# A change to a kernel

A Trainium2 kernel in raw Bass. Each change is traced through the code before it is run; then its result is given, and at the end why.

## The inputs

From the reference program:

~~~python
kernel_name = 'mk_perceiver_d2_seqx_r4_3e1d93'
~~~

The reference program's inputs, by name, type and shape:

~~~text
x: float32 [2, 64, 1024]
ctx_4096: float32 [2, 1024, 1024]
L0_xattn_x1_scale: float32 [1]
L0_xattn_x1_zp: float32 [1]
L0_xattn_x2_scale: float32 [1]
L0_xattn_x2_zp: float32 [1]
L0_attn_W_in: float32 [4096, 1024]
L0_attn_conv_w: float32 [2048, 4]
L0_attn_conv_b: float32 [2048]
L0_attn_Wx: float32 [96, 2048]
L0_attn_dt_ln_w: float32 [64]
L0_attn_b_ln_w: float32 [16]
L0_attn_c_ln_w: float32 [16]
L0_attn_Wdt: float32 [2048, 64]
L0_attn_dt_bias: float32 [2048]
L0_attn_A: float32 [2048, 16]
L0_attn_D_param: float32 [2048]
L0_attn_W_out: float32 [1024, 2048]
L0_ffn_W_base: float32 [1024, 1024]
L0_ffn_b_base: float32 [1024]
L0_ffn_W_router: float32 [8, 1024]
L0_ffn_A: float32 [8, 16, 1024]
L0_ffn_B: float32 [8, 1024, 16]
L1_xattn_Wq: float32 [1024, 1024]
L1_xattn_bq: float32 [1024]
L1_xattn_Wk: float32 [1024, 1024]
L1_xattn_bk: float32 [1024]
L1_attn_Wq: float32 [1024, 1024]
L1_attn_Wk: float32 [1024, 256]
L1_attn_Wv: float32 [1024, 256]
L1_attn_Wo: float32 [1024, 1024]
L1_ffn_up: float32 [16, 64, 256]
L1_ffn_down: float32 [16, 256, 64]
L1_ffn_perm: int32 [1024]
~~~

## The kernel

This version passes the check below. Parts that the changes do not touch are left out, as marked.

~~~python
from contextlib import ExitStack
import concourse.bass as bass
from concourse import mybir
ALU = mybir.AluOpType
ACT = mybir.ActivationFunctionType
AX = mybir.AxisListType.X
F32 = mybir.dt.float32
BF16 = mybir.dt.bfloat16
F32R = mybir.dt.float32r
I32 = mybir.dt.int32
U8 = mybir.dt.uint8
P = 128
B, L = 2, 64
D = 1024
KT = D // P
UK = 4
UN = 512
UNIT = UK * UN
SPARE = 2
SLOTS = 7
LN_EPS = 1e-5
DI = 2048
DT = DI // P
NS = 16
R = 64
CK = 4
NB = 2 * DI // UN
SSM = R + 2 * NS
RMS_EPS = 1e-6
GD = UN // P
NG = DT // GD
HN = NS // 2
STEPS = 2 * DT
SUMS = 6
DIRECT = 1
DVE_TIMES_C = (5, 11, 18, 24)
STATES = 4
Z_AT = (2, 6)
DU_AT = (4, 10, 16)
GATE_AT = (8, 13, 19, 30)
GATE_TILE_AT = (2, 4, 6, 8, 10, 12, 14, 16, 18, 20, 21, 22, 24, 25, 26, 27)
GATE_HALF = 2
NE, RANK = 8, 16
LORA_SCALE = 2.0
XSCALE = 1.0 / 32.0
H, HKV, DH = 32, 8, 32
GQ = H // HKV
ASCALE = float(DH) ** -0.5
MH, MD, MM = 16, 64, 256
QMID = 128.0
# ... lines 51 to 64 left out
def perceiver(nc, dram, out):
    units = unit_list()
    first = {}
# ... lines 68 to 71 left out
    with ExitStack() as stack:
        def sb(name, shape, dtype=F32):
            return stack.enter_context(nc.sbuf_tensor(name, shape, dtype))
        def sem(name):
            return stack.enter_context(nc.semaphore(name))
# ... lines 77 to 79 left out
        hT = sb("hT", [P, KT, P])
        ident = sb("ident", [P, P])
        small = sb("small", [P, 640])
        with nc.sbuf_tensor("arena_halves", [P, 24576], F32R) as arena_r:
            pass
        arena = sb("arena", [P, 24576])
        with nc.sbuf_tensor("rounded", [P, 4 * DI], F32R) as rounded:
            pass
        plain = sb("plain", [P, 4 * DI])
        split = sb("split", [P, 2, KT, P], F32R)
        psum = stack.enter_context(nc.psum_tensor("psum", [P, 8, 512], F32))
        def carve(tile, start, *dims):
            size = 1
            for d in dims:
                size *= d
            ap = tile[:, start:start + size]
            if len(dims) == 2:
                ap = ap.rearrange("p (a b) -> p a b", a=dims[0])
            if len(dims) == 3:
                ap = ap.rearrange("p (a b c) -> p a b c", a=dims[0], b=dims[1])
            return ap
# ... lines 101 to 145 left out
        codes_junk = carve(arena, 9216, D)
        ctx_code = arena[:, 13408:13408 + UNIT // 2].bitcast(U8).rearrange("p (s n) -> p s n", s=2)
        q1_code = arena[:, 14432:14432 + D // 4].bitcast(U8)
        uT = arena[:, 0:DT * B * (L + 3)].rearrange("p (k b t) -> p k b t", k=DT, b=B)
        zbuf = carve(arena, 0, NG, UN)
        uc = carve(arena, 2144, DT, P)
        delta = carve(arena, 4192, DT, P)
        sg = carve(arena, 6240, DT, P)
        cwide = carve(arena, 8288, NS * P)
        dA = carve(arena, 10336, 3, HN * P)
        state = [plain[:, 3 * HN * P:4 * HN * P]] + [carve(arena, 13408 + HN * P * i, HN * P) for i in range(STATES - 1)]
        cdiag = carve(arena, 23296, NS, L)
        ident2 = carve(arena, 24320, L)
        proj = carve(arena, 16480, 3, UN)
        tanh = carve(arena, 18016, 2, UN)
        wxT = carve(arena, 19040, DT, SSM)
        wdtT = carve(arena, 20576, DI)
        a_par = carve(arena, 22624, DT, NS)
        ssm = carve(arena, 22880, SSM)
        rms_junk = carve(arena, 22976, R)
        dtT = carve(arena, 23040, P)
        half_ones = carve(arena, 23168, P)
        bdiag = plain[:, 0:NS * L].rearrange("p (n t) -> p n t", n=NS)
        du = plain[:, NS * L:NS * L + DI]
        sg_high = carve(arena_r, 4192 - UN, DT, P)
        sg_low = carve(arena_r, 6240, DT, P)
        unit_halves = [ap.rearrange("p (a k n) -> p a k n", a=2, k=UK) for ap in (
            rounded[:, 2 * UNIT:4 * UNIT], rounded[:, 0:2 * UNIT], arena_r[:, 11392:11392 + 2 * UNIT])]
        w_ar = carve(arena, 0, KT, NE * RANK + NE)
        lora_b = carve(arena, 1088, D)
        bk = carve(arena, 19040, D)
        b_base = arena[0:1, 20576:20576 + D]
        ones_row = arena[0:1, 2112:2112 + P]
        bq = carve(arena, 21600, D)
        lora_g = carve(arena, 23296, NE, RANK)
        lora_gT = carve(arena, 23424, P)
        above = carve(arena, 23552, NE, NE)
        ties = carve(arena, 23616, NE, NE)
        ring_more = carve(arena, 7168, UNIT)
        ring_spare = carve(arena, 11392, SPARE, UNIT)
        xq = carve(arena, 0, D)
        xq_split = carve(arena_r, 4096, 2, KT * P).rearrange("p a (k t) -> p a k t", k=KT)
        xk = carve(arena, 2048, D)
        xkT = carve(arena, 3072, KT, P)
        prob = carve(arena, 4096, D)
        probT = carve(arena, 5120, KT, P)
        junk = carve(arena, 1024, D)
        rope_c = carve(arena, 0, D)
        rope_s = carve(arena, 1024, D)
        qrot = carve(arena, 2048, D)
        krot = carve(arena, 3072, HKV * DH)
        krep = carve(arena, 3328, HKV, GQ, DH)
        aqT = carve(arena, 4352, KT, P)
# ... lines 199 to 227 left out
        const_ready = sem("const_ready")
        stats_ready = sem("stats_ready")
        var_ready = sem("var_ready")
        rstd_ready = sem("rstd_ready")
        h_ready = sem("h_ready")
        hT_psum = sem("hT_psum")
        hT_lo = sem("hT_lo")
        hT_hi = sem("hT_hi")
        hs_high = sem("hs_high")
        hs_low = sem("hs_low")
        hT_sum = sem("hT_sum")
        x_ready = sem("x_ready")
        dve_step = sem("dve_step")
        act_step = sem("act_step")
        scales_ready = sem("scales_ready")
        ctx_scaled = sem("ctx_scaled")
        q1_ready = sem("q1_ready")
        qneg_ready = sem("qneg_ready")
        q_step = sem("q_step")
        q_summed = sem("q_summed")
        x_offset = sem("x_offset")
        q1_psum = sem("q1_psum")
        q1T_ready = sem("q1T_ready")
        q_done = sem("q_done")
        edge_zero = sem("edge_zero")
        conv_halved = sem("conv_halved")
        first_tap = sem("first_tap")
        proj_psum = sem("proj_psum")
        proj_sb = sem("proj_sb")
        projT_psum = sem("projT_psum")
        projT_read = sem("projT_read")
        conv_half = sem("conv_half")
        tanh_ready = sem("tanh_ready")
        gated = sem("gated")
        ssm_psum = sem("ssm_psum")
        ssm_sum = sem("ssm_sum")
        ssm_inv = sem("ssm_inv")
        ssm_normed = sem("ssm_normed")
        dtT_psum = sem("dtT_psum")
        dtT_ready = sem("dtT_ready")
        z_psum = sem("z_psum")
        z_abs = sem("z_abs")
        z_exp = sem("z_exp")
        softlog = sem("softlog")
        delta_ready = sem("delta_ready")
        du_ready = sem("du_ready")
        duT_psum = sem("duT_psum")
        du_copied = sem("du_copied")
        bdiag_ready = sem("bdiag_ready")
# ... lines 277 to 347 left out
        g_hi = sem("g_hi")
        up_psum = sem("up_psum")
        hidden_ready = sem("hidden_ready")
        down_psum = sem("down_psum")
        o_high = sem("o_high")
        o_low = sem("o_low")
        placed = sem("placed")
        y_ready = sem("y_ready")
        last_use = [(ctx_scaled, n + 1 + n // 7) for n in range(8)]
        middle = 0
        split_units = []
        split_done = []
        def uses(*signals, split=False):
            nonlocal middle
            for signal in signals:
                if signal is None:
                    middle += 1
                    signal = (unit_used, middle)
                if split:
                    split_units.append(len(last_use))
                    split_done.append(signal)
                    signal = (unit_low, len(split_done))
                last_use.append(signal)
        for j in range(NB):
            uses(None, (proj_psum, j + 1))
        uses(None, None)
        uses(None, None)
        for nh in range(2):
            uses(None, (y_psum, nh + 1), split=True)
        uses(None, None, None, None, split=True)
        uses(None, (xq_psum, 1), None, (xq_psum, 2), split=True)
        uses(None, None, (xk_psum, 1), (xk_psum, 2), split=True)
        for signal in (score_psum, xatt_psum):
            for pair in range(2):
                uses(None)
                last_use.append(last_use[-1])
            uses((signal, 1), (signal, 1), (signal, 2), (signal, 2))
        uses(None, (kv_psum, 1), split=True)
        uses(None, (aq_psum, 1), None, (aq_psum, 2), split=True)
        uses(None, None, (ao_psum, 1), (ao_psum, 2), split=True)
        more = first["x_wq"] + 1
        spare = range(first["ctx_again"], first["ctx_again"] + SPARE)
        before_spare = split_done[sum(n < spare[0] for n in split_units) - 1]
        turns = []
        slot_of = []
        for n in range(len(units)):
            if n in spare:
                slot_of.append(SLOTS + 1 + spare.index(n))
            else:
                turns.append(n % SLOTS if n < more else SLOTS if n == more else turns[-SLOTS - 1])
                slot_of.append(turns[-1])
        def place(n):
            if slot_of[n] > SLOTS:
                return ring_spare[:, slot_of[n] - SLOTS - 1, :]
            return ring_more if slot_of[n] == SLOTS else ring[:, slot_of[n], :]
        def before(n):
            return max(m for m in range(n) if slot_of[m] == slot_of[n])
        def slot(n):
            return place(n).rearrange("p (k n) -> p k n", k=UK)
        def arrived(eng, n):
            if n in spare:
                eng.wait_ge(unit_in[SLOTS + 1], 16 * SPARE)
            else:
                eng.wait_ge(unit_in[slot_of[n]], 16 * slot_of[:n + 1].count(slot_of[n]))
        def code_parts(n):
            return (slice(0, UNIT // 2), slice(UNIT // 2, UNIT)) if n == 7 else (slice(0, UNIT),)
        def proj_bank(j):
            return j % 3 if j <= NG else 4
        def turn_bank(j):
            return 3 + j % 2 if j < NG else 5
        def z_bank(g):
            return 6 + g if g < 2 else 5
        def input_bank(s, b):
            return 2 * (s % 2) + b
        def rows_of(b):
            return slice(L * b, L * b + L)
        def wide(ap, count):
            n = ap.shape[1]
            return ap.rearrange("p (u n) -> p u n", u=1).to_broadcast([P, count, n])
        def along(ap, count):
            n = ap.shape[1]
            return ap.rearrange("p (n u) -> p n u", u=1).to_broadcast([P, n, count])
# ... lines 430 to 456 left out
        def _(pool):
# ... lines 458 to 465 left out
            def rstd_of(n):
                pool.wait_ge(var_ready, n + 1)
                pool.tensor_tensor(rstd, var_eps, minus_half[:, 0:1], ALU.pow).then_inc(rstd_ready, 1)
# ... lines 469 to 475 left out
            def q(ins):
                q_steps[0] += 1
                ins.then_inc(q_step, 1)
                pool.wait_ge(q_step, q_steps[0])
# ... lines 480 to 494 left out
            def time_by_u(g):
                pool.wait_ge(delta_ready, g + 1)
                v = slice(GD * g, GD * g + GD)
                pool.tensor_tensor(zbuf[:, g, :].rearrange("p (k t) -> p k t", k=GD), delta[:, v, :], uc[:, v, :],
                                   ALU.mult).then_inc(du_ready, 1)
            def states(s):
                return state[s % STATES].rearrange("p (b q) -> p b q", b=B)
            products = 0
            for s in range(STEPS - DIRECT):
                if s in DVE_TIMES_C:
                    pool.wait_ge(dve_prod, DVE_TIMES_C.index(s) + 1)
                else:
                    pool.wait_ge(scan_done, s + 1)
                    if s < 2:
# ... lines 509 to 533 left out
            for r in range(GQ):
                pool.wait_ge(hmax_ready, r + 1)
                v = aprob[:, r, :, :]
                pool.tensor_tensor(v, v, along(hmax[:, r, :], L), ALU.subtract).then_inc(as_ready, 1)
            rstd_of(5)
        @block.scalar
        def _(act):
            steps = [0]
            def step(ins):
                steps[0] += 1
                ins.then_inc(act_step, 1)
                act.wait_ge(act_step, steps[0])
            act.dma_start(quant, dram["quant"].to_broadcast([P, 4])).then_inc(quant_in, 16)
            act.dma_start(tri, dram["tri"]).then_inc(tri_in, 16)
            act.wait_ge(const_ready, 3)
            step(act.activation(const_warm, const_warm, ACT.Identity))
            act.wait_ge(scales_ready, 1)
            for n in range(8):
                if n == 2:
                    act.wait_ge(q1_ready, 1)
                    act.activation(codes_junk, h[:, :], ACT.Copy, accum_out=q_sum).then_inc(q_summed, 1)
                arrived(act, n)
                if n >= 2:
                    act.wait_ge(ctx_coded, n - 1)
                for cols in code_parts(n):
                    act.activation(ctx_code[:, n % 2, cols], ring[:, slot_of[n], cols], ACT.Identity, bias=quant[:, 3:4],
                                   scale=qrec[:, 1:2]).then_inc(ctx_scaled, 1)
            def left_high(turned, count):
                for half in range(2):
                    act.wait_ge(turned, count + half - 1)
                    v = slice(4 * half, 4 * half + 4)
                    act.activation(split[:, 0, v, :], psum[:, 6 + half, :], ACT.Copy).then_inc(hs_high, 1)
            act.wait_ge(hT_psum, 1)
            act.activation(hT[:, 0:4, :], psum[:, 6, :], ACT.Copy).then_inc(hT_lo, 1)
            def proj_copy(j):
                act.wait_ge(proj_psum, j + 1)
                if j >= 3:
                    act.wait_ge(projT_psum, j - 2)
                act.activation(proj[:, j % 3, :], psum[:, proj_bank(j), :], ACT.Copy).then_inc(proj_sb, 1)
            def half_tanh(n):
                act.wait_ge(conv_half, n + 1)
                if n >= 2:
                    act.wait_ge(gated, n - 1)
                v = uc[:, GD * n:GD * n + GD, :].rearrange("p k t -> p (k t)")
                act.activation(tanh[:, n % 2, :], v, ACT.Tanh).then_inc(tanh_ready, 1)
            def gate_tanh(q):
                act.wait_ge(projT_psum, NG + q + 1)
                act.wait_ge(gated, NG + q - 1)
                act.activation(tanh[:, q % 2, :], psum[:, turn_bank(NG + q), :], ACT.Tanh, scale=0.5).then_inc(tanh_ready, 1)
            def softplus_exp(g):
                act.wait_ge(z_psum, g + 1)
                v = delta[:, GD * g:GD * g + GD, :]
                act.activation(v, psum[:, z_bank(g), :].rearrange("p (k t) -> p k t", k=GD), ACT.Abs).then_inc(z_abs, 1)
                act.wait_ge(z_abs, g + 1)
                act.activation(v, v, ACT.Exp, scale=-1.0).then_inc(z_exp, 1)
            def softplus_log(g):
                act.wait_ge(z_exp, g + 1)
                v = delta[:, GD * g:GD * g + GD, :]
                act.activation(v, v, ACT.Ln, bias=1.0).then_inc(softlog, 1)
            def du_copy(g):
                act.wait_ge(duT_psum, g + 1)
                act.activation(du[:, UN * g:UN * g + UN], psum[:, 5, :], ACT.Copy).then_inc(du_copied, 1)
            def c_copy(c):
                act.wait_ge(c_psum, 2)
                act.activation(cwide[:, UN * c:UN * c + UN], psum[:, c, :], ACT.Copy).then_inc(c_ready, 1)
            def last_tap(g):
                act.wait_ge(projT_read, g + 1)
                for k in range(GD * g, GD * g + GD):
                    last = act.activation(uc[:, k, :].rearrange("p (b t) -> p b t", b=B), uT[:, k, :, CK - 1:], ACT.Identity,
                                          bias=conv_b[:, k:k + 1], scale=conv_w[:, k, CK - 1:CK])
                last.then_inc(first_tap, 1)
            for j in range(3):
                proj_copy(j)
                last_tap(j)
                if j:
                    half_tanh(j - 1)
            proj_copy(3)
            half_tanh(2)
            half_tanh(3)
            proj_copy(4)
            act.wait_ge(dtT_psum, 1)
            act.wait_ge(const_ready, 5)
            act.activation(dtT[0:R, :], psum[0:R, 5, 128:256], ACT.Copy).then_inc(dtT_ready, 1)
            act.preload_act_table_set("natural_log_exp_and_others")
            def decay(s, between=None):
                k = s // 2
                act.wait_ge(delta_ready, k // GD + 1)
                if s == 0:
                    act.wait_ge(edge_zero, 1)
                if s >= 3:
                    act.wait_ge(scan_done, s - 2)
                for n in range(HN):
                    if n == HN // 2 and between:
                        between()
                    to = dA[:, s % 3, :].rearrange("p (b n t) -> p b n t", b=B, n=HN)[:, :, n, 1:]
                    of = delta[:, k, :].rearrange("p (b t) -> p b t", b=B)[:, :, 1:]
                    state_no = HN * (s % 2) + n
                    last = act.activation(to, of, ACT.Exp, scale=a_par[:, k, state_no:state_no + 1])
# ... lines 632 to 641 left out
            def gated_high(g):
                act.wait_ge(yg_ready, g + 1)
                v = slice(GD * g, GD * g + GD)
                act.activation(sg_high[:, v, :], sg[:, v, :], ACT.Copy).then_inc(sg_high_ready, 1)
            def high(m):
                arrived(act, split_units[m])
                if m >= 3:
                    act.wait_ge(*split_done[m - 3])
                if m % 3 == 2 and split_units[m - 3] < spare[0] < split_units[m]:
                    act.wait_ge(*last_use[spare[-1]])
                act.activation(unit_halves[m % 3][:, 0, :, :], slot(split_units[m]), ACT.Copy).then_inc(unit_high, 1)
            for s in range(3, STEPS):
                decay(s)
# ... lines 655 to 667 left out
                if s == 26:
                    act.wait_ge(du_copied, NG)
                    act.dma_start(lora_b, dram["lora_b"]).then_inc(rank_in, 16)
                    act.dma_start(w_ar, dram["w_ar"]).then_inc(rank_in, 16)
# ... lines 672 to 685 left out
            for half in range(2):
                act.wait_ge(hs_low, half + 1)
                act.activation(hT[:, 4 * half:4 * half + 4, :], psum[:, 6 + half, :], ACT.Copy).then_inc(hT_sum, 1)
            high(7)
            high(8)
            act.wait_ge(top_ready, 1)
            act.activation(gate, logit, ACT.Exp, bias=top).then_inc(exp_ready, 1)
            act.wait_ge(gT_psum, 1)
            act.activation(lora_gT, psum[:, 3, 0:P], ACT.Copy).then_inc(gT_ready, 1)
            high(9)
            high(10)
# ... lines 697 to 699 left out
            def query_high(half):
                act.wait_ge(xqT_psum, half + 1)
                act.activation(xq_split[:, 0, 4 * half:4 * half + 4, :], psum[:, 4 + half, :], ACT.Copy).then_inc(xs_high, 1)
            query_high(0)
            high(13)
# ... lines 705 to 707 left out
            act.wait_ge(xk_psum, 1)
            act.activation(xk[:, 0:UN], psum[:, 2, :], ACT.Copy).then_inc(xk_lo, 1)
            act.wait_ge(xkT_psum, 1)
            act.activation(xkT[:, 0:4, :], psum[:, 6, :], ACT.Copy).then_inc(xkT_lo, 1)
            act.wait_ge(sbias_ready, 1)
            for nh in range(2):
                act.activation(prob[:, nh * UN:nh * UN + UN], psum[:, nh, :], ACT.Exp, bias=sbias, scale=XSCALE,
                               accum_out=ssum2[:, nh:nh + 1]).then_inc(prob_ready, 1)
            act.wait_ge(probT_psum, 1)
            act.activation(probT[:, 0:4, :], psum[:, 4, :], ACT.Copy).then_inc(probT_lo, 1)
            high(16)
            left_high(hT_psum, 8)
# ... lines 720 to 727 left out
            for b in range(B):
                rows = slice(L * b, L * b + L)
                to = vdup[rows, b, :].rearrange("p (h d) -> p h d", h=HKV)
                act.activation(to[:, :, 0:DH], psum[rows, 0, 256:512].rearrange("p (h d) -> p h d", h=HKV),
                               ACT.Copy).then_inc(v_ready, 1)
            high(21)
            for n in range(2):
                act.wait_ge(akT_psum, n + 1)
                act.activation(akT[:, 4 * n:4 * n + 4, :], psum[:, 4 + n, :], ACT.Copy).then_inc(akT_ready, 1)
            for n in range(2):
                high(22 + n)
                act.wait_ge(aqT_psum, n + 1)
                act.activation(aqT[:, 4 * n:4 * n + 4, :], psum[:, 6 - 2 * n, :], ACT.Copy).then_inc(aqT_ready, 1)
            for r in range(GQ):
                act.wait_ge(as_ready, r + 1)
                act.activation(aprob[:, r, :, :], aprob[:, r, :, :], ACT.Exp).then_inc(ap_ready, 1)
                if r % 2:
                    act.wait_ge(apT_psum, r)
                    act.activation(aprobT[:, 4 * r - 4:4 * r, :], psum[:, 3 + r, :], ACT.Copy).then_inc(apT_even, 1)
            high(24)
            left_high(attnT_psum, 2)
            high(25)
            left_high(hT_psum, 10)
            act.wait_ge(g_psum, 1)
            act.activation(picked[:, 0:UN], psum[:, 4, :], ACT.Copy).then_inc(picked_lo, 1)
            act.wait_ge(gT_turned, 1)
            act.activation(gT[:, 0:4, :], psum[:, 6, :], ACT.Copy).then_inc(g_lo, 1)
            for q in range(4):
                for r in range(2):
# ... lines 757 to 760 left out
            act.wait_ge(down_psum, 1)
            act.activation(split[:, 0, 0:4, :], psum[:, 0, :], ACT.Copy).then_inc(o_high, 1)
        @block.tensor
        def _(pe):
            def transpose4(bank, tile, first_col, signal):
                for k in range(4):
                    c = first_col + P * k
                    last = pe.transpose(psum[:, bank, P * k:P * k + P], tile[:, c:c + P], ident[:, :])
                last.then_inc(signal, 1)
# ... lines 770 to 805 left out
            def left_half(a, k):
                return split[:, a, k, :]
            def transpose_h(n):
                for half in range(2):
                    pe.wait_ge(h_ready, 2 * n + half + 1)
                    transpose4(6 + half, h, UN * half, hT_psum)
            transpose_h(1)
            def turn(j):
                pe.wait_ge(proj_sb, j + 1)
                if j >= 2 and j < NG:
                    pe.wait_ge(projT_read, j - 1)
                if j == NG:
                    pe.wait_ge(delta_ready, 4)
                if j > NG:
                    pe.wait_ge(du_copied, min(j - NG + 2, NG))
                if j == NB - 1:
                    pe.wait_ge(gated, NB - 1)
                transpose4(turn_bank(j), proj[:, j % 3, :], 0, projT_psum)
            w_in = first["w_in"]
            def w_in_product(j, k):
                u = 2 * j + k // UK
                if k == 0 and j >= 3:
                    pe.wait_ge(*((proj_sb, j - 2) if j <= NG else (proj_sb, j) if j > NG + 1 else (projT_read, NG)))
                if k % UK == 0:
                    pe.wait_ge(hT_lo, 1)
                    pe.wait_ge(hT_hi, 1)
                    arrived(pe, w_in + u)
                last = pe.matmul(psum[:, proj_bank(j), :], hT[:, k, :], slot(w_in + u)[:, k % UK, :], start=(k == 0),
                                 stop=(k == KT - 1))
                if k % UK == UK - 1:
                    last.then_inc(proj_psum if k == KT - 1 else unit_used, 1)
            gate_tiles = iter([(j, k) for j in range(NG, NB) for k in range(KT)])
            def gate_products(count):
                for _ in range(count):
                    w_in_product(*next(gate_tiles))
            def small_projection(g):
                if g == 0:
                    pe.wait_ge(mamba_in, 80)
                pe.wait_ge(gated, g + 1)
                for k in range(GD * g, GD * g + GD):
                    last = pe.matmul(psum[:, 5, 0:SSM], uc[:, k, :], wxT[:, k, :], start=(k == 0), stop=(k == DT - 1))
                if g == NG - 1:
                    last.then_inc(ssm_psum, 1)
            def time_steps(g):
                if g == 0:
                    pe.wait_ge(const_ready, 5)
                    pe.wait_ge(dtT_ready, 1)
                if g >= 2:
                    pe.wait_ge(du_copied, g - 1)
                for k in range(GD * g, GD * g + GD):
                    last = pe.matmul(psum[:, z_bank(g), P * (k % GD):P * (k % GD) + P], wdtT[0:R + 1, P * k:P * k + P],
                                     dtT[0:R + 1, :], start=True, stop=True)
                last.then_inc(z_psum, 1)
            def turn_dt():
                pe.wait_ge(ssm_normed, 1)
                pe.transpose(psum[0:R, 5, 128:256], ssm[:, 0:R], ident[:, :]).then_inc(dtT_psum, 1)
            def spread_c(half):
                if half == 0:
                    pe.wait_ge(cdiag_ready, 1)
                    pe.wait_ge(proj_sb, NG + 1)
                for b in range(B):
                    last = pe.matmul(psum[:, 2 * half + b, :], half_ones[rows_of(b), :],
                                     cdiag[rows_of(b), HN * half:HN * half + HN, :], start=True, stop=True)
                last.then_inc(c_psum, 1)
            def turn_du(g):
                pe.wait_ge(du_ready, g + 1)
                if g == 0:
                    pe.wait_ge(ssm_sum, 1)
                if g == 1:
                    pe.wait_ge(delta_ready, 3)
                if g >= 2:
                    pe.wait_ge(gated, NG + g - 1)
                transpose4(5, zbuf[:, g, :], 0, duT_psum)
            def scan_input(s):
                if s % (2 * GD) == 0:
                    pe.wait_ge(du_copied, s // (2 * GD) + 1)
                if s == 0:
                    pe.wait_ge(bdiag_ready, 1)
                    pe.wait_ge(c_rest, 2)
                if s == 1:
                    pe.wait_ge(c_rest, 3)
                    pe.wait_ge(c_ready, 1)
                if s >= 2:
                    pe.wait_ge(scan_done, s - 1)
                k = s // 2
                left = slice(P * k, P * k + P)
                right = slice(HN * (s % 2), HN * (s % 2) + HN)
                for b in range(B):
                    last = pe.matmul(psum[:, input_bank(s, b), :], du[rows_of(b), left], bdiag[rows_of(b), right, :], start=True,
                                     stop=True)
                last.then_inc(dbu_ready, 1)
            for j in range(NG):
                for k in range(KT):
                    if j and k == 2:
                        turn(j - 1)
                    w_in_product(j, k)
            gate_products(1)
            turn(3)
            gate_products(5)
            for g in range(3):
                small_projection(g)
            gate_products(1)
            small_projection(3)
            gate_products(3)
            turn_dt()
            gate_products(1)
            time_steps(0)
            time_steps(1)
            gate_products(2)
            spread_c(0)
            spread_c(1)
            turn_du(0)
            gate_products(2)
            scan_input(0)
            gate_products(1)
            scan_input(1)
            def state_sum(s):
                paired = s < STEPS - DIRECT
                pe.wait_ge(*((pairs_ready, s + 1) if paired else (dve_prod, len(DVE_TIMES_C) + s - STEPS + DIRECT + 1)))
                k = s // 2
                g = k // GD
                if s % (2 * GD) == 0 and g < 2:
                    pe.wait_ge(delta_ready, g + 1)
                if g >= 2:
                    pe.wait_ge(yg_ready, g - 1)
                cols = slice(P * (k % GD), P * (k % GD) + P)
                v = state[s % STATES].rearrange("p (b n t) -> p n b t", b=B, n=HN)
                count = SUMS if paired else HN
                for n in range(count):
                    last = pe.matmul(psum[:, 6 + g % 2, cols], ident[:, :], v[:, n, :, :],
                                     start=(s % 2 == 0 and n == 0), stop=(s % 2 == 1 and n == count - 1))
                last.then_inc(reduced, 1)
            for s in range(2, STEPS):
# ... lines 939 to 943 left out
                if s in GATE_AT:
                    turn(NG + GATE_AT.index(s))
                if s in GATE_TILE_AT:
                    gate_products(1)
                if s >= 3:
                    state_sum(s - 3)
            def output(nh, k):
                u = first["w_out"] + nh + 2 * (k // GD)
                if k % GD == 0:
                    arrived(pe, u)
                if k == 0:
                    pe.wait_ge(gated, NB)
                last = pe.matmul(psum[:, 4 + nh, :], sg[:, k, :], slot(u)[:, k % GD, :], start=(k == 0), stop=False)
                if k % GD == GD - 1:
                    last.then_inc(unit_used, 1)
# ... lines 959 to 970 left out
            for nh in range(2):
                for g in range(GATE_HALF, NG):
                    pe.wait_ge(sg_low_ready, g - GATE_HALF + 1)
                    split_products(4 + nh, lambda a, k: (sg_low if a else sg_high)[:, k, :], 2 * nh + g - GATE_HALF, GD * g,
                                   False, g == NG - 1, y_psum if g == NG - 1 else unit_used)
            pe.wait_ge(bias_in, 48)
            pe.wait_ge(ones_set, 1)
# ... lines 978 to 987 left out
            def experts(nh):
                pe.matmul(psum[:, nh, :], lora_gT, lora_b[:, UN * nh:UN * nh + UN], start=False, stop=True).then_inc(base_psum, 1)
            def first_experts():
                pe.wait_ge(g_ready, 1)
                pe.transpose(psum[:, 3, 0:P], lora_g.rearrange("p e r -> p (e r)"), ident[:, :]).then_inc(gT_psum, 1)
                pe.wait_ge(gT_ready, 1)
                experts(0)
# ... lines 995 to 998 left out
            def query_half(a, k):
                return xq_split[:, a, k, :]
# ... lines 1001 to 1016 left out
            def batched(bank, left, u0, kh, signal):
                arrived(pe, u0)
                arrived(pe, u0 + 1)
                for k in range(UK):
                    for b in range(B):
                        last = pe.matmul(psum[L * b:L * b + L, bank, :], left[:, UK * kh + k, L * b:L * b + L],
                                         slot(u0 + b)[:, k, :], start=(kh == 0 and k == 0), stop=(kh == 1 and k == UK - 1))
                last.then_inc(signal if kh else unit_used, 1)
            pe.wait_ge(xkT_lo, 1)
            for kh in range(2):
# ... lines 1027 to 1053 left out
            def scores(r, half):
                for j in range(4 * half, 4 * half + 4):
                    for b in range(B):
                        rows = slice(DH * r, DH * r + DH)
                        cols = slice(L * b, L * b + L)
                        last = pe.matmul(psum[cols, r, L * j:L * j + L], aqT[rows, j, cols], akT[rows, j, cols],
                                         start=True, stop=True, tile_position=(DH * r, L * b))
                if half:
                    last.then_inc(as_psum, 1)
# ... lines 1063 to 1071 left out
            def turn_prob(r):
                pe.wait_ge(ap_ready, r + 1)
                transpose4(4 + r, flat[:, r, :], 0, apT_psum)
            def weighted_values(r):
                pe.wait_ge(*((apT_odd if r % 2 else apT_even), r // 2 + 1))
                if r % 2 == 0:
                    pe.wait_ge(hmax_ready, 3 + r // 2)
# ... lines 1079 to 1100 left out
            def second_half():
                pe.wait_ge(attn_ready, 2)
                transpose4(7, attn, UN, attnT_psum)
# ... lines 1104 to 1118 left out
            for half in range(2):
                pe.wait_ge(picked_hi if half else picked_lo, 1)
                transpose4(6 + half, picked, UN * half, gT_turned)
            up = place(first["mlp_up"]).rearrange("p (a m) -> p a m", a=MH // 2)
# ... lines 1123 to 1125 left out
            for a in range(MH // 2):
                pe.wait_ge(g_hi if a >= 4 else g_lo, 1)
                for m in range(2):
                    for r in range(2):
# ... lines 1130 to 1143 left out
            for nh in range(2):
                for part, signal in enumerate((o_high, o_low)):
                    for k in range(KT):
                        if nh == 0 and k % 4 == 0:
                            pe.wait_ge(signal, k // 4 + 1)
                        if nh == 0 and part == 0:
                            pe.wait_ge(place_ready, k + 1)
                        last = pe.matmul(psum[:, 2 + nh, :], split[:, part, k, :], onehot[:, k, UN * nh:UN * nh + UN],
                                         start=(part == 0 and k == 0), stop=(part == 1 and k == KT - 1))
                last.then_inc(placed, 1)
        @block.vector
        def _(dve):
            steps = [0]
            def step(ins):
                steps[0] += 1
                ins.then_inc(dve_step, 1)
                dve.wait_ge(dve_step, steps[0])
            def halves(nh):
                return slice(UN * nh, UN * nh + UN)
            def statistics(nh):
                dve.bn_stats(stats[:, nh, :], x[:, halves(nh)]).then_inc(stats_ready, 1)
            def norm(n):
                dve.wait_ge(stats_ready, 2 * n + 2)
                step(dve.bn_aggr(mv, stats.rearrange("p a b -> p (a b)")))
                dve.tensor_scalar(var_eps, mv[:, 1:2], LN_EPS, None, ALU.add).then_inc(var_ready, 1)
                dve.wait_ge(rstd_ready, n + 1)
                for nh in range(2):
                    dve.tensor_scalar(h[:, halves(nh)], x[:, halves(nh)], mv[:, 0:1], rstd, ALU.subtract,
                                      ALU.mult).then_inc(h_ready, 1)
            updates = [0]
            def x_updated(ins):
                ins.then_inc(x_ready, 1)
                updates[0] += 1
                dve.wait_ge(x_ready, updates[0])
                statistics((updates[0] - 1) % 2)
            def add_to_x(nh, bank):
                x_updated(dve.tensor_tensor(x[:, halves(nh)], x[:, halves(nh)], psum[:, bank, :], ALU.add))
# ... lines 1181 to 1187 left out
            step(dve.tensor_scalar(q1_code, h[:, :], qrec[:, 0:1], quant[:, 2:3], ALU.mult, ALU.add))
            dve.tensor_scalar(h[:, :], q1_code, QMID, None, ALU.subtract).then_inc(q1_ready, 1)
            dve.tensor_scalar(qneg, quant[:, 2:4], -1.0, QMID, ALU.mult, ALU.add).then_inc(qneg_ready, 1)
            def code(n):
                for part, cols in enumerate(code_parts(n)):
                    dve.wait_ge(ctx_scaled, n + part + 1)
                    dve.tensor_scalar(q2[:, n, cols], ctx_code[:, n % 2, cols], QMID, None, ALU.subtract).then_inc(ctx_coded, 1)
            code(0)
            for half in range(2):
# ... lines 1197 to 1199 left out
            def context_offset(nh):
                dve.wait_ge(q_done, nh + 1)
                step(dve.scalar_tensor_tensor(out=x[:, halves(nh)], in0=psum[:, 2 + nh, :], scalar=q_col, in1=x[:, halves(nh)],
                                              op0=ALU.mult, op1=ALU.add))
            def context_product(nh):
                x_updated(dve.scalar_tensor_tensor(out=x[:, halves(nh)], in0=psum[:, nh, :], scalar=q_s12,
                                                   in1=x[:, halves(nh)], op0=ALU.mult, op1=ALU.add))
            code(2)
            code(3)
            code(4)
            code(5)
            code(6)
            code(7)
            dve.wait_ge(x_offset, 1)
            for nh in range(2):
                context_offset(nh)
                context_product(nh)
            norm(1)
            def left_low(count):
                for half in range(2):
                    v = slice(4 * half, 4 * half + 4)
                    dve.wait_ge(hs_high, count + half - 1)
                    dve.tensor_tensor(split[:, 1, v, :], psum[:, 6 + half, :].rearrange("p (k t) -> p k t", k=4),
                                      split[:, 0, v, :].bitcast(F32), ALU.subtract).then_inc(hs_low, 1)
            dve.wait_ge(hT_psum, 2)
            dve.tensor_copy(hT[:, 4:8, :], psum[:, 7, :]).then_inc(hT_hi, 1)
            dve.wait_ge(mamba_in, 80)
            dve.wait_ge(edge_zero, 2)
            def conv_in(g):
                dve.wait_ge(projT_psum, g + 1)
                dve.tensor_copy(uT[:, GD * g:GD * g + GD, :, CK - 1:],
                                psum[:, turn_bank(g), :].rearrange("p (k b t) -> p k b t", k=GD, b=B)).then_inc(projT_read, 1)
            def conv(g):
                dve.wait_ge(projT_read, g + 1)
                if g < NG - 1:
                    dve.wait_ge(first_tap, g + 1)
                else:
                    for k in range(GD * g, GD * g + GD):
                        last = dve.tensor_scalar(uc[:, k, :].rearrange("p (b t) -> p b t", b=B), uT[:, k, :, CK - 1:],
                                                 conv_w[:, k, CK - 1:CK], conv_b[:, k:k + 1], ALU.mult, ALU.add)
                    step(last)
                for j in range(CK - 1):
                    for k in range(GD * g, GD * g + GD):
                        to = uc[:, k, :].rearrange("p (b t) -> p b t", b=B)
                        last = dve.scalar_tensor_tensor(out=to, in0=uT[:, k, :, j:j + L], scalar=conv_w[:, k, j:j + 1], in1=to,
                                                        op0=ALU.mult, op1=ALU.add)
                    if j < CK - 2:
                        step(last)
                last.then_inc(conv_half, 1)
            def silu(n):
                dve.wait_ge(tanh_ready, n + 1)
                if n < NG:
                    to = uc[:, GD * n:GD * n + GD, :].rearrange("p k t -> p (k t)")
                    of = to
                else:
                    to = sg[:, GD * (n - NG):GD * (n - NG) + GD, :].rearrange("p k t -> p (k t)")
                    of = psum[:, turn_bank(n), :]
                dve.scalar_tensor_tensor(out=to, in0=tanh[:, n % 2, :], scalar=1.0, in1=of, op0=ALU.add,
                                         op1=ALU.mult).then_inc(gated, 1)
            dve.tensor_scalar(small[:, 320:416], small[:, 320:416], 0.5, None, ALU.mult).then_inc(conv_halved, 1)
            dve.wait_ge(conv_halved, 1)
            conv_in(0)
            conv(0)
            conv_in(1)
            silu(0)
            conv(1)
            conv_in(2)
            silu(1)
            conv(2)
            conv_in(3)
            silu(2)
            conv(3)
            silu(3)
            dve.wait_ge(ssm_psum, 1)
            step(dve.tensor_copy(ssm, psum[:, 5, 0:SSM]))
            parts = [(0, R), (R, R + NS), (R + NS, SSM)]
            for i, (a, c) in enumerate(parts):
                step(dve.tensor_tensor_reduce(out=rms_junk[:, 0:c - a], in0=ssm[:, a:c], in1=ssm[:, a:c], scale=1.0, scalar=0.0,
                                              op0=ALU.mult, op1=ALU.add, accum_out=rms_sum[:, i:i + 1]))
            for i, (a, c) in enumerate(parts):
                last = dve.tensor_scalar(rms_var[:, i:i + 1], rms_sum[:, i:i + 1], 1.0 / (c - a), RMS_EPS, ALU.mult, ALU.add)
            last.then_inc(ssm_sum, 1)
            dve.wait_ge(ssm_inv, 1)
            for i, (a, c) in enumerate(parts):
                dve.scalar_tensor_tensor(out=ssm[:, a:c], in0=ssm[:, a:c], scalar=rms_inv[:, i:i + 1], in1=rms_w[:, a:c],
                                         op0=ALU.mult, op1=ALU.mult).then_inc(ssm_normed, 1)
            dve.wait_ge(ssm_normed, 3)
            dve.wait_ge(const_ready, 6)
            dve.tensor_tensor(bdiag, wide(ident2, NS), along(ssm[:, R:R + NS], L), ALU.mult).then_inc(bdiag_ready, 1)
            def softplus_out(g):
                dve.wait_ge(softlog, g + 1)
                v = delta[:, GD * g:GD * g + GD, :].rearrange("p k t -> p (k t)")
                dve.scalar_tensor_tensor(out=v, in0=psum[:, z_bank(g), :], scalar=0.0, in1=v, op0=ALU.max,
                                         op1=ALU.add).then_inc(delta_ready, 1)
            def c_rest_copy(c):
                dve.wait_ge(c_psum, c // 2 + 1)
                dve.tensor_copy(cwide[:, UN * c:UN * c + UN], psum[:, c, :]).then_inc(c_rest, 1)
# ... lines 1297 to 1303 left out
            def scan(s):
                dve.wait_ge(dA_ready, s + 1)
                dve.wait_ge(dbu_ready, s + 1)
                if s >= STATES:
                    dve.wait_ge(reduced, s - STATES + 1)
                p = input_bank(s, 0)
                dve.tensor_tensor_scan(state[s % STATES], dA[:, s % 3, :], psum[:, p:p + 2, :].rearrange("p a b -> p (a b)"),
                                       0.0, ALU.mult, ALU.add).then_inc(scan_done, 1)
            def times_c(s):
                dve.wait_ge(scan_done, s + 1)
                c = cwide[:, HN * P * (s % 2):HN * P * (s % 2) + HN * P]
                dve.tensor_tensor(state[s % STATES], state[s % STATES], c, ALU.mult).then_inc(dve_prod, 1)
            def gate_y(g):
                dve.wait_ge(reduced, 2 * GD * (g + 1))
                for k in range(GD * g, GD * g + GD):
                    cols = slice(P * (k % GD), P * (k % GD) + P)
                    last = dve.scalar_tensor_tensor(out=uc[:, k, :], in0=uc[:, k, :], scalar=d_par[:, k:k + 1],
                                                    in1=psum[:, 6 + g % 2, cols], op0=ALU.mult, op1=ALU.add)
                step(last)
                v = slice(GD * g, GD * g + GD)
                dve.tensor_tensor(sg[:, v, :], sg[:, v, :], uc[:, v, :], ALU.mult).then_inc(yg_ready, 1)
            def gated_low(g):
                dve.wait_ge(sg_high_ready, g - GATE_HALF + 1)
                v = slice(GD * g, GD * g + GD)
                dve.tensor_tensor(sg_low[:, v, :], sg[:, v, :], sg_high[:, v, :].bitcast(F32), ALU.subtract).then_inc(
                    sg_low_ready, 1)
            for s in range(STEPS):
# ... lines 1331 to 1337 left out
                if s in GATE_AT:
                    silu(NG + GATE_AT.index(s))
                if s >= 12 and (s - 12) % 8 == 0:
                    gate_y((s - 12) // 8)
            def low(m):
                dve.wait_ge(unit_high, m + 1)
                unit = unit_halves[m % 3]
                dve.tensor_tensor(unit[:, 1, :, :], slot(split_units[m]), unit[:, 0, :, :].bitcast(F32),
                                  ALU.subtract).then_inc(unit_low, 1)
            gated_low(GATE_HALF)
            low(0)
# ... lines 1349 to 1390 left out
            def query(nh):
                dve.wait_ge(xq_psum, nh + 1)
                dve.tensor_tensor(xq[:, halves(nh)], psum[:, nh, :], bq[:, halves(nh)], ALU.add).then_inc(xq_ready, 1)
            def query_low(half):
                dve.wait_ge(xs_high, half + 1)
                v = slice(4 * half, 4 * half + 4)
                dve.tensor_tensor(xq_split[:, 1, v, :], psum[:, 4 + half, :].rearrange("p (k t) -> p k t", k=4),
                                  xq_split[:, 0, v, :].bitcast(F32), ALU.subtract).then_inc(xs_low, 1)
            query(0)
            low(12)
# ... lines 1401 to 1438 left out
            def rotate(source, heads, to, signal):
                v = source.rearrange("p (h d) -> p h d", h=heads)
                c = rope_c[:, 0:heads * DH].rearrange("p (h d) -> p h d", h=heads)
                s = rope_s[:, 0:heads * DH].rearrange("p (h d) -> p h d", h=heads)
                hd = DH // 2
                dve.tensor_tensor(c, v, wide(cosf, heads), ALU.mult)
                dve.tensor_tensor(s[:, :, 0:hd], v[:, :, hd:], wide(sinf[:, 0:hd], heads), ALU.mult)
                step(dve.tensor_tensor(s[:, :, hd:], v[:, :, 0:hd], wide(sinf[:, hd:], heads), ALU.mult))
                dve.tensor_tensor(to.rearrange("p (h d) -> p h d", h=heads), c, s, ALU.add).then_inc(signal, 1)
# ... lines 1448 to 1469 left out
            def prob_copy(r):
                dve.wait_ge(apT_psum, r + 1)
                dve.tensor_copy(aprobT[:, 4 * r:4 * r + 4, :], psum[:, 4 + r, :]).then_inc(apT_odd, 1)
            def divide(hi):
                dve.wait_ge(pv_psum, hi + 1)
                for odd in range(2):
                    q = 2 * odd + hi
                    o = psum[:, q, 0:HKV * (DH + 1)].rearrange("p (n d) -> p n d", n=HKV)
                    inv = oinv[:, q, :]
                    step(dve.reciprocal(inv.rearrange("p (n u) -> p n u", u=1), o[:, :, DH:]))
                    for a in range(2):
                        to = attn.rearrange("p (r j d) -> p r j d", r=GQ, j=HKV)[:, 2 * hi + a, odd::2, :]
                        last = dve.tensor_tensor(to, o[:, 4 * a:4 * a + 4, 0:DH], along(inv[:, 4 * a:4 * a + 4], DH), ALU.mult)
                last.then_inc(attn_ready, 1)
            def attn_low(half):
                v = slice(4 * half, 4 * half + 4)
                dve.wait_ge(hs_high, 7 + half)
                dve.tensor_tensor(split[:, 1, v, :], psum[:, 6 + half, :].rearrange("p (k t) -> p k t", k=4),
                                  split[:, 0, v, :].bitcast(F32), ALU.subtract).then_inc(hs_low, 1)
            prob_copy(1)
            divide(0)
# ... lines 1491 to 1508 left out
            def split_half(half, bank, high, low):
                v = slice(4 * half, 4 * half + 4)
                if half:
                    dve.tensor_copy(split[:, 0, v, :], psum[:, bank, :]).then_inc(high, 1)
                dve.wait_ge(high, half + 1)
                dve.tensor_tensor(split[:, 1, v, :], psum[:, bank, :].rearrange("p (k t) -> p k t", k=4),
                                  split[:, 0, v, :].bitcast(F32), ALU.subtract).then_inc(low, 1)
            dve.wait_ge(o_high, 1)
            split_half(0, 0, o_high, o_low)
# ... lines 1518 to 1522 left out
def kernel(**inputs):
# ... lines 1524 to 1527 left out
    def blocks(w):
        k, n = w.shape
        w = w.reshape(k // (UK * P), UK, P, n // UN, UN).transpose(3, 0, 2, 1, 4)
        return w.reshape(-1, P, UNIT)
    def tiles(w):
        return w.reshape(w.shape[0] // P, P, -1).transpose(1, 0, 2)
    def both(w0, w1):
        return np.stack([blocks(w0), blocks(w1)], 1).reshape(-1, P, UNIT)
    ctx = f["ctx_4096"]
    half = DH // 2
# ... lines 1538 to 1581 left out
    dram = {name: nc.dram_tensor(f"in_{name}", a.shape, mybir.dt.from_np(a.dtype), kind="ExternalInput").ap()
            for name, a in arrays.items()}
    out = nc.dram_tensor("out", (P, D), F32, kind="ExternalOutput").ap()
# ... lines 1585 to 1588 left out
~~~

## The check

Each version is built for the chip and then run in the instruction-level simulator with its race detector on. The run must end, and the outputs must be finite and agree with the reference within bounds. A version can fail by a data race, a semaphore race, a deadlock, NaN or inf, wrong values, a read of memory that it has not written, or a refusal by the build. The simulator fills memory that was never written with NaN and refuses most reads of bytes that still belong to an earlier tile.

## Change 1, to the kernel above

~~~diff
--- before.py
+++ after.py
@@ -171,6 +171,8 @@
         sg_low = carve(arena_r, 6240, DT, P)
         unit_halves = [ap.rearrange("p (a k n) -> p a k n", a=2, k=UK) for ap in (
             rounded[:, 2 * UNIT:4 * UNIT], rounded[:, 0:2 * UNIT], arena_r[:, 11392:11392 + 2 * UNIT])]
+        u_halves = [rounded[:, 2 * UNIT * n:2 * UNIT * n + 2 * UNIT].rearrange("p (a k n) -> p a k n", a=2, k=UK)
+                    for n in range(2)]
         w_ar = carve(arena, 0, KT, NE * RANK + NE)
         lora_b = carve(arena, 1088, D)
         bk = carve(arena, 19040, D)
@@ -249,6 +251,10 @@
         q1_psum = sem("q1_psum")
         q1T_ready = sem("q1T_ready")
         q_done = sem("q_done")
+        u_left_high = sem("u_left_high")
+        u_left_low = sem("u_left_low")
+        u_unit_high = sem("u_unit_high")
+        u_unit_low = sem("u_unit_low")
         edge_zero = sem("edge_zero")
         conv_halved = sem("conv_halved")
         first_tap = sem("first_tap")
@@ -369,7 +375,7 @@
                     signal = (unit_low, len(split_done))
                 last_use.append(signal)
         for j in range(NB):
-            uses(None, (proj_psum, j + 1))
+            uses(None, (u_unit_low, j + 1) if j < NG else (proj_psum, j + 1))
         uses(None, None)
         uses(None, None)
         for nh in range(2):
@@ -565,6 +571,17 @@
                     act.activation(split[:, 0, v, :], psum[:, 6 + half, :], ACT.Copy).then_inc(hs_high, 1)
             act.wait_ge(hT_psum, 1)
             act.activation(hT[:, 0:4, :], psum[:, 6, :], ACT.Copy).then_inc(hT_lo, 1)
+            for half in range(2):
+                act.wait_ge(hT_psum, 1 + half)
+                act.activation(split[:, 0, 4 * half:4 * half + 4, :], psum[:, 6 + half, :], ACT.Copy).then_inc(u_left_high, 1)
+            def u_high(j):
+                n = first["w_in"] + 2 * j + 1
+                arrived(act, n)
+                if j >= 2:
+                    act.wait_ge(proj_psum, j - 1)
+                act.activation(u_halves[j % 2][:, 0, :, :], slot(n), ACT.Copy).then_inc(u_unit_high, 1)
+            u_high(0)
+            u_high(1)
             def proj_copy(j):
                 act.wait_ge(proj_psum, j + 1)
                 if j >= 3:
@@ -604,6 +621,8 @@
                 last.then_inc(first_tap, 1)
             for j in range(3):
                 proj_copy(j)
+                if j < 2:
+                    u_high(2 + j)
                 last_tap(j)
                 if j:
                     half_tanh(j - 1)
@@ -894,11 +913,23 @@
                     last = pe.matmul(psum[:, input_bank(s, b), :], du[rows_of(b), left], bdiag[rows_of(b), right, :], start=True,
                                      stop=True)
                 last.then_inc(dbu_ready, 1)
+            def u_split_products(j):
+                pe.wait_ge(u_left_low, 2)
+                pe.wait_ge(u_unit_low, j + 1)
+                unit = u_halves[j % 2]
+                for k in range(UK):
+                    for w in range(2):
+                        pe.matmul(psum[:, proj_bank(j), :], split[:, 0, UK + k, :], unit[:, w, k, :], start=False, stop=False)
+                for k in range(UK):
+                    last = pe.matmul(psum[:, proj_bank(j), :], split[:, 1, UK + k, :], unit[:, 0, k, :], start=False,
+                                     stop=(k == UK - 1))
+                last.then_inc(proj_psum, 1)
             for j in range(NG):
-                for k in range(KT):
+                for k in range(UK):
                     if j and k == 2:
                         turn(j - 1)
                     w_in_product(j, k)
+                u_split_products(j)
             gate_products(1)
             turn(3)
             gate_products(5)
@@ -1223,6 +1254,18 @@
                                       split[:, 0, v, :].bitcast(F32), ALU.subtract).then_inc(hs_low, 1)
             dve.wait_ge(hT_psum, 2)
             dve.tensor_copy(hT[:, 4:8, :], psum[:, 7, :]).then_inc(hT_hi, 1)
+            dve.wait_ge(u_left_high, 2)
+            for half in range(2):
+                v = slice(4 * half, 4 * half + 4)
+                dve.tensor_tensor(split[:, 1, v, :], psum[:, 6 + half, :].rearrange("p (k t) -> p k t", k=4),
+                                  split[:, 0, v, :].bitcast(F32), ALU.subtract).then_inc(u_left_low, 1)
+            def u_low(j):
+                dve.wait_ge(u_unit_high, j + 1)
+                unit = u_halves[j % 2]
+                dve.tensor_tensor(unit[:, 1, :, :], slot(first["w_in"] + 2 * j + 1), unit[:, 0, :, :].bitcast(F32),
+                                  ALU.subtract).then_inc(u_unit_low, 1)
+            u_low(0)
+            u_low(1)
             dve.wait_ge(mamba_in, 80)
             dve.wait_ge(edge_zero, 2)
             def conv_in(g):
@@ -1259,9 +1302,11 @@
             dve.tensor_scalar(small[:, 320:416], small[:, 320:416], 0.5, None, ALU.mult).then_inc(conv_halved, 1)
             dve.wait_ge(conv_halved, 1)
             conv_in(0)
+            u_low(2)
             conv(0)
             conv_in(1)
             silu(0)
+            u_low(3)
             conv(1)
             conv_in(2)
             silu(1)
~~~

### Trace

1. Hunks, in order.
 - `u_halves`: two views of `rounded`, columns 0:4096 and 4096:8192, F32R.
 - Four new semaphores: `u_left_high`, `u_left_low`, `u_unit_high`, `u_unit_low`.
 - `uses(...)`: for j < 4 the second w_in unit is released by `(u_unit_low, j + 1)`.
 - Scalar queue: copies PSUM banks 6 and 7 into `split[:, 0]`; then `u_high(0)`, `u_high(1)`.
 - Scalar loop: `u_high(2)`, `u_high(3)` after `proj_copy(0)`, `proj_copy(1)`.
 - Tensor queue: k 4..7 of each j < 4 is replaced by `u_split_products(j)`.
 - Vector queue: `split[:, 1]` from banks 6 and 7; `u_low(0)`, `u_low(1)`.
 - Vector queue: `u_low(2)` after `conv_in(0)`, `u_low(3)` after `silu(0)`.

2. Space of `u_halves`. UNIT = 4·512 = 2048, so each view holds 4096 elements and the two end at 8192 = 4·DI, exactly the width of `rounded`. `rounded` is released before `plain` is allocated with the same shape, the alias that the kernel already uses for `unit_halves`. Nothing new is allocated.

3. What else lives in those bytes? `bdiag` is plain 0:1024, `du` is 1024:3072 and `state[0]` is 3072:4096. The first of these writes is `bdiag`, after `ssm_psum`, which needs `gated` 4. `silu(3)` follows `conv_in(3)`, hence `turn(3)`, hence `proj_sb` 4 and `proj_psum` 4. PE has finished all four split products by then. The placement of `q2` is left out. If it is in `plain`, its last PE reads precede `q_done` or the product that `context_product` consumes, which precedes `norm(1)`, `h_ready`, the transposes and `hT_psum`, on which ACT waits before any `u_high`. Nothing printed contradicts the reuse.

4. Ring units. Eight context units precede w_in by `last_use`, taking w_in to start at 8; the second halves are then 9, 11, 13, 15. Unit 15 is in slot 1, reusing unit 8, whose release is `unit_used` 1, raised by `w_in_product(0, 3)`. Unit 16 reuses slot 2 after `u_unit_low` 1; that DVE increment follows DVE's read, which itself waited on ACT's read by `u_unit_high`. PE no longer reads units 9, 11, 13, 15 directly. The `None` entries still match the k = 3 increments, so the numbering of `unit_used` is unchanged.

5. Reuse of the two halves. `u_high(2)` waits `proj_psum` 1, `u_high(3)` waits 2; `u_split_products(0)` and `(1)` raise those on their last matmul, after all reads of that half. The DVE write into `[:, 1]` then waits on `u_unit_high`. Closed by `act.wait_ge(proj_psum, j - 1)`.

6. Deadlock? PE j=0 needs `u_unit_low` 1 and `u_left_low` 2; both come from DVE before `conv_in(0)`. At j=1, `turn(0)` needs `proj_sb` 1, given by `proj_copy(0)`; the split product needs `u_low(1)`, also early. At j=2, `turn(1)` needs `proj_sb` 2, and the split product needs `u_low(2)`, which sits behind `conv_in(0)` and `u_high(2)`: available after `projT_psum` 1 and `proj_psum` 1. At j=3, `turn(2)` needs `proj_sb` 3 and `projT_read` 1. ACT reaches `proj_copy(2)` after `u_high(3)`, `last_tap(1)` (from `conv_in(1)`, from `turn(1)`) and `half_tanh(0)` (from `conv(0)`). `u_low(3)` needs `silu(0)`, that is `half_tanh(0)`, which is reachable before j=3's product. No cycle shows.

7. Accumulation. For j=0, `w_in_product(0, 0)` has start=True; k 1..3 and all split matmuls have start=False, and the last has stop=True. The group alone uses bank 0 then; j=1 uses bank 1, j=2 bank 2, j=3 bank 0 after `proj_sb` 1. `turn` writes banks 3 and 4. Mixing fp32 and F32R matmuls in one group keeps one fp32 accumulator. The sum high·high + high·low + low·high drops only low·low, so values should hold. Left columns `UK + k` pair with rows 4..7 held in the second unit: right.

8. `split` and operands. ACT Copy into F32R and DVE subtract into F32R use the forms that `left_high` and `left_low` use; DVE has only one PSUM input. The later `left_high` overwrite comes after the mamba stage, well behind `proj_psum` 4. Tensor operands are both F32R.

9. Now the PSUM reads around the transposes. PE's `transpose_h(1)` gives `hT_psum` 1 for bank 6 and 2 for bank 7. ACT reads bank 6 for `hT[:, 0:4, :]`, then bank 6 again for `split`, then with half=1:
`act.wait_ge(hT_psum, 1 + half)` and a read of `psum[:, 6 + half, :]`, bank 7, all 128 partitions.
DVE has `dve.wait_ge(hT_psum, 2)` and `dve.tensor_copy(hT[:, 4:8, :], psum[:, 7, :])`, also bank 7, all partitions.

10. Is there any wait between those two reads? ACT's read waits only for `hT_psum` 2. It does not wait for `hT_hi`, which DVE raises on completing the copy. DVE's copy does not wait for `u_left_high`; that wait, `dve.wait_ge(u_left_high, 2)`, comes after the copy on the DVE queue. So both become ready from the same PE increment and run on independent engines. ACT does have two bank 6 copies first, but DVE may also arrive late, and delay is no ordering.

11. Does reading against reading matter? The Trainium skill's PSUM page states that any two different engines on one bank × quadrant at once raise PSUM_COLLISION, ScalarE reads against VectorE reads included, and that colliding readers mostly get wrong data. The kernel's own form agrees: `left_low` waits `hs_high` before reading the bank that ACT read, `query_low` waits `xs_high`, and ACT's later `hT` copies wait `hs_low` before reading bank 6 + half. In the old code bank 7 had DVE as its only reader here, so no such wait was needed.

12. Bank 6 by contrast: both ACT reads are on one queue, and DVE reads it after `u_left_high` 2. DVE's second read of bank 7 is also after `u_left_high` 2. Only the `hT[:, 4:8, :]` copy is loose. PE next writes bank 6 in `time_steps(0)`, behind `u_left_low` and the split products of all j < 4, so that is ordered.

13. Weighing: flow, counts, reuse and arithmetic all close on the printed lines; `split_products` and the pool's early lines are left out and do not bear on this. The one fault is ACT and DVE reading PSUM bank 7 with nothing ordering them, met right after `transpose_h(1)`. The forecast is a PSUM bank conflict reported as a data race; the doubt is whether the detector counts two unordered reads.

Verdict before the run: it fails with a data race (chance of passing: 27 in 100).

### Result

The version failed with a data race.

~~~text
PsumBankConflict: PSUM bank conflict (core 0): Activation READ(psum) and the earlier DVE READ(psum) both use PSUM bank 7, partitions 0-31, and nothing orders them: the earlier instruction is DVE instruction #32 and engine Activation is only synchronized with DVE instructions through #31.
Prior Instruction I-2723 : DVE TensorCopy wait:S[hT_psum]>=2 out=[dt.float32@hT_set+512:[[1024, 128], [1, 512]]] in=[dt.float32@psum_set+3584:[[4096, 128], [1, 512]]]  update:S[hT_hi]++1
Current Instruction I-429 : ACT Activation wait:S[hT_psum]>=2 out=[dt.float32r@split_set+512:[[2048, 128], [1, 512]]] in=[dt.float32@psum_set+3584:[[4096, 128], [1, 512]], 0, 1, 0] func=ActivationFunctionType.Copy  update:S[u_left_high]++1
~~~

## Trying a fix

Steps 9 to 11 found this fault: I-2723 is DVE's `hT_hi` copy and I-429 ACT's half=1 `split` copy, both on bank 7 after `hT_psum` 2. ACT knows DVE only through #31, not #32. The repair must make ACT wait for `hT_hi` 1 before that read.

~~~diff
--- before.py
+++ after.py
@@ -574,4 +574,6 @@
             for half in range(2):
                 act.wait_ge(hT_psum, 1 + half)
+                if half:
+                    act.wait_ge(hT_hi, 1)
                 act.activation(split[:, 0, 4 * half:4 * half + 4, :], psum[:, 6 + half, :], ACT.Copy).then_inc(u_left_high, 1)
             def u_high(j):
~~~

DVE raises `hT_hi` when its bank 7 copy completes, so ACT reads afterwards; DVE's second read still waits for `u_left_high` 2. The DVE copy needs only `hT_psum` 2, so the new wait closes no cycle, and no count or space changes. The remaining risk is a second fault hidden by the first, in the left-out users of `plain` and the ring, or in the mixed accumulation. The printed orderings support a pass. Chance of passing: 87 in 100.

The patched version passed the check.

The pass confirms that waiting on `hT_hi` orders the two reads of bank 7 and hides no second fault in the simulator; the patched version was not run on a chip. The patch cures the fault and gives up only the overlap of those reads. "The repair must make ACT wait for `hT_hi` 1" is too strong: the DVE copy could instead wait for `u_left_high` 2, which needs nothing from that copy.

## Why change 1 failed

The deciding rule is on the Trainium skill's PSUM page: two engines on one bank and quadrant at once collide, a ScalarE read with a VectorE read included, and colliding reads mostly return wrong data. A chip run would be harmed whenever the two reads overlap; whether they do in this kernel was not tried on a chip. Before the change, the printed lines show Vector as the only reader of bank 7 at this point.

The trace in hindsight. Steps 9 to 11 decided it. Step 13's doubt, "whether the detector counts two unordered reads", is settled: it does. Recounted: two views of 4096 fill 8192; the second halves are units 9, 11, 13, 15; unit 15 is in slot 1 after unit 8. Step 3 rested in part on a guess, since the place of `q2` is not printed; the patched version keeps that reuse of `rounded` and passes. It also keeps the waits of step 6, adds one on `hT_hi`, and finishes, so no deadlock shows in the simulator.

To carry over. When a change adds an access to a PSUM bank, check that a semaphore orders it against every read or write by another engine in the same bank and quadrant, reads against reads included: a shared wait on the producer does not order two readers.
